# A change to a kernel

A Trainium2 kernel in raw Bass. Each change is traced through the code before it is run; then its result is given, and at the end why.

## The inputs

From the reference program:

~~~python
kernel_name = 'mk_gnn_resnorm_d4_gnn_r64_7ea0d1'
~~~

The reference program's inputs, by name, type and shape:

~~~text
x: float32 [100000, 128]
src: int32 [25000]
dst: int32 [25000]
edge_attr3_10x16: float32 [25000, 10, 16]
edge_weight: float32 [25000]
L0_gnn_W1: float32 [128, 160]
L0_gnn_b1: float32 [128]
L0_gnn_W2: float32 [128, 128]
L0_gnn_b2: float32 [128]
L1_gnn_W_self: float32 [128, 128]
L1_gnn_b_self: float32 [128]
L1_gnn_W_neigh: float32 [128, 128]
L1_gnn_b_neigh: float32 [128]
L2_gnn_w_s: float32 [128, 128]
L2_gnn_w_n: float32 [128, 128]
L3_gnn_W1: float32 [3, 128, 256]
L3_gnn_b1: float32 [256]
L3_gnn_W2: float32 [3, 256, 128]
L3_gnn_b2: float32 [128]
~~~

## The kernel

This version passes the check below. Parts that the changes do not touch are left out, as marked.

~~~python
from contextlib import ExitStack
import concourse.bass as bass
from concourse import mybir
F32 = mybir.dt.float32
F16 = mybir.dt.float16
I32 = mybir.dt.int32
U8 = mybir.dt.uint8
ALU = mybir.AluOpType
ACT = mybir.ActivationFunctionType
P = 128
NODES = 100000
EDGES = 25000
ATTR = 160
HID = 256
TILES = -(-EDGES // P)
QUADS = TILES // 4
SLOTS = TILES * P
FULL = EDGES // P
# ... lines 19 to 21 left out
PAD = 1 << 20
BINS = -(-NODES // P)
EPS = 1e-5
RING = 4
assert TILES == 4 * QUADS and QUADS % 2 == 1 and BLOCKS % 2 == 0
class Turn:
    def __init__(self, c):
        self.c, self.b, self.r = c, c & 1, c % RING
    def less(self, k):
        return Turn(self.c - k)
    def lin(self, scale, add=0):
        return scale * self.c + add
    def inside(self, n):
        return 0 <= self.c < n
class Signal:
    def __init__(self, sem, per, turns):
        self.sem, self.per, self.start, at = sem, per, {}, 0
# ... lines 39 to 41 left out
    def value(self, p, g, back=0, k=None):
        return g.less(back).lin(self.per[p], self.start[p] + (self.per[p] if k is None else k))
    def wait(self, eng, p, g, back=0, k=None):
        if g.c >= back:
            eng.wait_ge(self.sem, self.value(p, g, back, k))
class Transfer:
    def __init__(self, sems, n, turns):
        self.sems, self.n, self.start, self.end = sems, n, {}, {}
        at = [0] * len(sems)
        for p in n:
            self.start[p] = tuple(at)
            at = [a + 16 * n[p] * len(range(j, turns[p], len(sems))) for j, a in enumerate(at)]
# ... lines 54 to 56 left out
    def wait(self, eng, p, g, back=0):
        if g.c >= back:
            g = g.less(back)
            j = g.c % len(self.sems)
            eng.wait_ge(self.sems[j], self.start[p][j] + 16 * self.n[p] * (g.c // len(self.sems) + 1))
# ... lines 62 to 67 left out
def gnn_kernel(nc, x, src, dst, attr, ew, W1, b1, W2, b2, Wself, bself, Wneigh, bneigh, ws, wn, G1, gb1, G2, gb2, out):
    ctx = ExitStack()
    with ctx:
        def sb(name, shape, dt=F32):
            return ctx.enter_context(nc.sbuf_tensor(name, shape, dt))
        def sem(name):
            return ctx.enter_context(nc.semaphore(name))
# ... lines 75 to 84 left out
        def quad_of(t, g, half=0):
# ... lines 86 to 92 left out
        dst_col, ew_col, lap_w, mask, winv = (sb(n, [P, TILES]) for n in ("dst_col", "ew_col", "lap_w", "mask", "winv"))
# ... lines 94 to 98 left out
        ident, center, half_center, ones, A1, wn_c, ws_sb, wn_sb, W1Ta, W2T = (
            sb(n, [P, P]) for n in ("ident", "center", "half_center", "ones", "A1", "wn_c", "ws_sb", "wn_sb", "W1Ta", "W2T"))
# ... lines 101 to 104 left out
        c0h, b1c, b2h, gb2_row = (sb(n, [P, P]) for n in ("c0h", "b1c", "b2h", "gb2_row"))
        gb1_row = sb("gb1_row", [P, HID])
        gb1_col = sb("gb1_col", [P, 2])
# ... lines 108 to 110 left out
        xin, y0, y1, u2, x3, x3b, outb = (sb(n, [P, 2, 4, P]) for n in ("xin", "y0", "y1", "u2", "x3", "x3b", "outb"))
        yTa, yTb, yTc = (sb(n, [P, 4, P]) for n in ("yTa", "yTb", "yTc"))
        y3 = sb("y3", [P, 2, 4, P])
        hT = sb("hT", [P, 2, 4, P])
        rows, hb = sb("rows", [P, RING, 4, HID]), sb("hb", [P, 2, 4, HID])
# ... lines 116 to 122 left out
        xe, oe = (sb(n, [P, RING, 4, P]) for n in ("xe", "oe"))
        agg_a, agg_b, gb_in = x3, x3b, y0
        hTs = (hT, u2)
        pre_in = (y0, x3b)
        ps = ctx.enter_context(nc.psum_tensor("ps", [P, 8, 512], F32))
        def bank(n):
# ... lines 129 to 141 stand in the diff
        def transfer(name, at_once=2, **n):
            return Transfer([sem(f"{name}_{j}") for j in range(at_once)], n, turns)
        x_gathered = transfer("x_gathered", tgt0=4, src0=4)
        attr_in = transfer("attr_in", RING, tgt0=1)
        out_scattered = transfer("out_scattered", RING, LU=4)
        x_in = transfer("x_in", nodes=1)
        xe_in = transfer("xe_in", RING, L1=1, L2=1, T1=1, LH=1, LU=1)
        pre_arrived = transfer("pre_arrived", T2=1)
        x3_in = transfer("x3_in", LU=1)
        rows_in = transfer("rows_in", RING, L1=4, L2=4, T1=4, T2=4, LH=4, LU=4)
# ... lines 152 to 155 left out
        oe_st = transfer("oe_st", RING, L1=1, L2=1, T1=1, T2=1, LH=1)
        more_st = transfer("more_st", src0=1, T1=1, T2=1, LH=1)
        x3_st = transfer("x3_st", src0=1)
        h_st = transfer("h_st", src0=1)
        y0_made = signal("y0_made", "src0 nodes")
        x3_made = signal("x3_made", "src0 nodes")
        x3b_made = signal("x3b_made", "nodes")
        bn0, mv0, rs0, y1_made = (signal(n, "src0 nodes") for n in ("bn0", "mv0", "rs0", "y1_made"))
        u2_made, bn2, mv2, tv2, rs2 = (signal(n, "src0 nodes") for n in ("u2_made", "bn2", "mv2", "tv2", "rs2"))
        y3_made, bn3, mv3, rs3, off3_made, looked_up = (
            signal(n, "nodes") for n in ("y3_made", "bn3", "mv3", "rs3", "off3_made", "looked_up"))
        x1_made, rs1, x2_made, h_biased = (signal(n, "src0") for n in ("x1_made", "rs1", "x2_made", "h_biased"))
        same_made, ew_put, ws_turned, ws_taken, ws_max = (
# ... lines 169 to 175 stand in the diff
        out_made = signal("out_made", "tgt0 nodes L1 L2 LH LU")
        pre_added = signal("pre_added", "T2")
        y0T_kept, sd0, y1T_kept, squared, x3T_kept, sd2 = (
            signal(n, "src0 nodes") for n in ("y0T_kept", "sd0", "y1T_kept", "squared", "x3T_kept", "sd2"))
        sd1, h_kept = signal("sd1", "src0"), signal("h_kept", "src0 T2")
        sd3 = signal("sd3", "nodes")
        hidden = signal("hidden", {"nodes": 2, "T2": 1})
        softplus, ln_e = signal("softplus", {"tgt0": 3}), signal("ln_e", "tgt0")
        sd_e = signal("sd_e", "tgt0 L1 L2 LU")
# ... lines 185 to 191 stand in the diff
        summed = signal("summed", {p: 1 for p in AGG})
        turned = signal("turned", "L1 L2 T1 LU")
        lap_turned = signal("lap_turned", "T1")
        first_product = signal("first_product", "tgt0 T1 T2")
        product = signal("product", "tgt0 L1 L2 T2 LH")
        h_turned = signal("h_turned", "T2")
# ... lines 198 to 203 stand in the diff
        def skip(eng, p):
            enter(eng, p)
            leave(eng)
        def leave(eng):
# ... lines 208 to 210 left out
        def cols(t, n, dt=F32):
            v = flat(t)[:, n * TILES:(n + 1) * TILES]
            return v if dt == F32 else v.bitcast(dt)
        src_i, dst_i, nxt_i, t_i, s_i = (cols(xin, n, I32) for n in range(5))
        a_src, b_src, a_dst, b_dst, rep = (cols(y0, n) for n in range(5))
        v_tile, v_lane, src_f, nxt_f = (cols(y1, n) for n in range(4))
        s2_i, t_f, has = cols(outb, 0, I32), cols(outb, 1), cols(outb, 2)
        hot = hb[:].rearrange("p a k d -> p (a k d)").bitcast(F16)
        hot_bin = [[hot[:, (2 * b + j) * BINS:(2 * b + j + 1) * BINS] for j in range(2)] for b in range(2)]
        hot_lane = [[hot[:, 4 * BINS + (3 * b + j) * P:4 * BINS + (3 * b + j + 1) * P] for j in range(3)] for b in range(2)]
        iotas = y3[:, 0].rearrange("p k d -> p (k d)").bitcast(F16)
        iota_bin, iota_lane = iotas[:, 0:BINS], iotas[:, BINS:BINS + P]
        table = rows[:].rearrange("p a k d -> p (a k d)")[:, 0:2 * BINS].rearrange("p (n c) -> p n c", c=2)
        raw_G1 = flat(x3)[:, 0:3 * HID].rearrange("p (n d) -> p n d", n=3)
        raw_G2 = flat(x3b)[:, 0:6 * P].rearrange("p (n d) -> p n d", n=6)
        raw = yTa[:].rearrange("p k d -> p (k d)")
# ... lines 227 to 233 stand in the diff
        def _(sp):
            def load(dst_ap, src_ap):
                sp.dma_start(dst_ap, src_ap).then_inc(loaded, 16)
            def row(v):
# ... lines 238 to 247 stand in the diff
                load(raw_Wn, Wneigh)
                load(ws_sb[:, :], ws)
                load(wn_sb[:, :], wn)
                load(raw_G1, G1.rearrange("n p d -> p n d"))
                load(raw_G2, G2.rearrange("n (j p) d -> p (n j) d", p=P))
                for t, s in ((b1_col, b1), (bs_col, bself), (bn_col, bneigh)):
                    load(t[:, :], s.rearrange("(p a) -> p a", a=1))
                load(gb1_col[:, :], gb1.rearrange("(j p) -> p j", p=P))
                load(b2h[:, :], row(b2).to_broadcast([P, P]))
                load(gb2_row[:, :], row(gb2).to_broadcast([P, P]))
                load(gb1_row[:, :], row(gb1).to_broadcast([P, HID]))
# ... lines 259 to 263 left out
            sp.wait_ge(loaded, 16 * LOADS)
            sp.wait_ge(tables_st, 48)
            leave(sp)
            def edge_pass(p, state=None, store=None):
                def state_load(g):
                    if state is None or not g.inside(QUADS):
                        return
                    if p in ("L1", "T1"):
                        turned.wait(sp, p, g, back=RING)
                    if p == "L2":
                        step.wait(sp, p, g, back=RING)
                    if p == "LH":
                        out_made.wait(sp, p, g, back=RING)
                    if p == "LU":
                        step.wait(sp, p, g, back=RING, k=2)
                    sp.dma_start(xe[:, g.r], quad_of(state, g)).then_inc(xe_in.of(g), 16)
                def more_load(g):
# ... lines 281 to 285 left out
                    if p == "LU":
                        step.wait(sp, p, g, back=2, k=3)
                        sp.dma_start(gb_in[:, g.b], quad_of(state3, g)).then_inc(x3_in.of(g), 16)
                def turn(g):
# ... lines 290 to 296 left out
                    elif p == "T2":
                        near_kept.wait(sp, p, g)
# ... lines 299 to 302 left out
                    if p == "T1":
                        pre_kept.wait(sp, p, g)
                        sp.dma_start(one(h_pre, g), hb[:, g.b].rearrange("p k d -> p (k d)")).then_inc(more_st.of(g), 16)
                    if p == "T2":
                        h_kept.wait(sp, p, g)
                        sp.dma_start(quad_of(state_h, g), hb[:, g.b]).then_inc(more_st.of(g), 16)
                    if p == "LH":
                        u_kept.wait(sp, p, g)
                        sp.dma_start(quad_of(lap2, g), y1[:, g.b]).then_inc(more_st.of(g), 16)
                enter(sp, p)
                for c in range(3):
                    state_load(Turn(c))
                more_load(Turn(0))
                run_turns(QUADS, LATE[p], turn)
                if store is not None:
                    oe_st.wait_all(sp, p)
                if p in more_st.n:
                    more_st.wait_all(sp, p)
                leave(sp)
            def attr_load(g):
                if not g.inside(QUADS):
                    return
                summed.wait(sp, "tgt0", g, back=RING)
                if g.c == QUADS - 1:
                    v = attr[(QUADS - 1) * 512:FULL * P, :].rearrange("(k p) d -> p k d", p=P)
                    sp.dma_start(rows[:, g.r, 0:3, 0:ATTR], v).then_inc(attr_in.of(g), 16)
                    sp.wait_ge(zeroed, 1)
                    sp.dma_start(rows[0:REST, g.r, 3, 0:ATTR], attr[FULL * P:EDGES, :]).then_inc(tail_in, 16)
                else:
                    v = attr[0:(QUADS - 1) * 512, :].rearrange("(q k p) d -> q p k d", p=P, k=4)
                    sp.dma_start(rows[:, g.r, :, 0:ATTR], one(v, g)).then_inc(attr_in.of(g), 16)
            def dst_load(g):
                if not g.inside(QUADS):
                    return
                same_made.wait(sp, "tgt0", g, back=2)
                lo, hi = max(512 * g.c - 1, 0), min(512 * g.c + 512, EDGES)
                at = lo - (512 * g.c - 1)
# ... lines 340 to 347 stand in the diff
                out_made.wait(sp, "tgt0", g)
                sp.dma_start(quad_of(state1, g), outb[:, g.b]).then_inc(out_st.of(g), 16)
# ... lines 350 to 356 stand in the diff
            def src0_turn(g):
                for signal_, g_, t, buf, tr in ((x1_made, g, state1, outb, out_st), (x2_made, g.less(1), state2, x3b, more_st),
                                                (x3_made, g.less(2), state3, x3, x3_st), (h_kept, g.less(4), state_h, hb, h_st)):
                    if g_.inside(QUADS):
# ... lines 361 to 364 left out
            for tr in (out_st, more_st, x3_st, h_st):
# ... lines 366 to 371 left out
            def nodes_turn(g):
                x_load(g.less(-2))
                g5 = g.less(5)
# ... lines 375 to 380 left out
            x_load(Turn(0))
            x_load(Turn(1))
# ... lines 383 to 393 left out
        def _(pool):
            gp = nc.gpsimd
            gp.memset(zeros[:, :], 0.0).then_inc(pstep, 1)
# ... lines 397 to 399 left out
            gp.memset(ones[:, :], 1.0).then_inc(pstep, 1)
            for n, v in enumerate((EPS / 4, EPS, EPS * EPS, 0.5)):
                gp.memset(consts[:, n:n + 1], v)
            pool.wait_ge(pstep, 2)
            gp.affine_select(out=ident[:, :], in_=ident[:, :], compare_op=ALU.not_equal, fill=1.0, base=0,
                             pattern=[[-1, P]], channel_multiplier=1).then_inc(pstep, 1)
            gp.iota(rows_of_src[:, :], pattern=[[512, QUADS], [1, 4]], base=SLOTS, channel_multiplier=4)
            gp.iota(rows_of_lap[:, :], pattern=[[0, TILES]], base=SLOTS, channel_multiplier=1)
            gp.iota(s2_i, pattern=[[1, TILES]], base=1, channel_multiplier=0)
            gp.iota(s_i, pattern=[[0, TILES]], base=0, channel_multiplier=1)
            gp.iota(flat(u2)[:, 0:BINS].bitcast(I32), pattern=[[1, BINS]], base=0, channel_multiplier=0).then_inc(pstep, 1)
            pool.wait_ge(pstep, 4)
            gp.drain().then_inc(fixed, 1)
            leave(pool)
            def gather(p, g, table_, index, dest, at, width, arrived, waits):
                for s, back in waits:
                    s.wait(pool, p, g, back=back)
                for k in range(4):
                    c = 4 * g.c + k
                    gp.indirect_dma_start(out=dest[:, at, k, 0:width], out_offset=None, in_=table_,
# ... lines 420 to 422 left out
            def put_weights(g):
                if not g.inside(QUADS):
                    return
                summed.wait(pool, "tgt0", g, back=RING)
# ... lines 427 to 435 stand in the diff
            put_weights(Turn(1))
            run_turns(QUADS, 0, tgt0_turn)
            leave(pool)
            def make_y0(p, g):
# ... lines 440 to 444 left out
                gp.tensor_tensor(y0[:, g.b], xin[:, g.b], all4(c0h[:, :]), ALU.add).then_inc(y0_made.sem, 1)
            def row_pass(p, n, meanwhile):
                def turn(g):
                    next_, g2, g3 = g.less(-1), g.less(2), g.less(3)
                    if next_.inside(n):
                        make_y0(p, next_)
                    if p == "nodes" and g3.inside(n):
                        x3_made.wait(pool, p, g3)
                        y3_made.wait(pool, p, g3, back=2)
                        gp.tensor_tensor(x3b[:, g3.b], x3[:, g3.b], all4(gb2_row[:, :]), ALU.add).then_inc(x3b_made.sem, 1)
                    meanwhile(g)
                    if g2.inside(n):
# ... lines 457 to 459 left out
                        for k in range(4):
                            i = gp.tensor_scalar(x3[:, g2.b, k, :], u2[:, g2.b, k, :], negm[:, g2.b, k:k + 1],
# ... lines 462 to 496 left out
            edge_pass("T2", lap1, rows_of_lap)
            edge_pass("LH", state_h, rows_of_src, HID)
            def last_turn(g):
                if g.less(-LEAD).inside(QUADS):
                    gather("LU", g.less(-LEAD), lap2, rows_of_lap, rows, g.less(-LEAD).r, P, rows_in, [(summed, RING)])
                g = g.less(LATE["LU"])
                if not g.inside(QUADS):
                    return
                out_made.wait(pool, "LU", g)
                for k in range(4):
                    c = 4 * g.c + k
                    gp.indirect_dma_start(out=out, in_=oe[:, g.r, k, :], in_offset=None, bounds_check=NODES - 1,
# ... lines 509 to 512 left out
            enter(pool, "LU")
            for c in range(LEAD):
                gather("LU", Turn(c), lap2, rows_of_lap, rows, c, P, rows_in, [])
            run_turns(QUADS, LATE["LU"], last_turn)
            out_scattered.wait_all(pool, "LU")
        @block.vector
        def _(dve):
            v = nc.vector
            links = [0]
            def link(i):
# ... lines 523 to 537 stand in the diff
            link(v.tensor_copy(iota_lane, flat(u2)[:, 0:P].bitcast(I32)))
            v.tensor_tensor(mask[:, :], src_f, dst_col[:, :], ALU.not_equal)
            link(v.tensor_tensor(rep, dst_col[:, :], nxt_f, ALU.not_equal))
            v.tensor_tensor(v_tile, v_tile, rep, ALU.mult)
            v.tensor_tensor(v_lane, v_lane, rep, ALU.mult)
            link(v.tensor_scalar(t_f, rep, -float(PAD), float(PAD), ALU.mult, ALU.add))
            v.tensor_tensor(out_row[:, :], t_f, dst_col[:, :], ALU.add)
            for ids, a, b in ((src_i, a_src, b_src), (dst_i, a_dst, b_dst)):
# ... lines 546 to 549 left out
            v.tensor_scalar(src_g[:, :], src_f, float(NODES - 1), None, ALU.min)
            link(v.tensor_scalar(dst_g[:, :], dst_col[:, :], float(NODES - 1), None, ALU.min))
            for j, ids in enumerate((src_g, dst_g)):
                v.tensor_scalar(t_i, ids[:, :], 7, None, ALU.logical_shift_right)
                link(v.tensor_scalar(s_i, ids[:, :], P - 1, None, ALU.bitwise_and))
                link(v.scalar_tensor_tensor(look_idx[:, :, j], s_i, float(BINS), t_i, ALU.mult, ALU.add))
            v.drain().then_inc(vstep, 1)
            def one_hot(g):
# ... lines 558 to 561 left out
                v.tensor_scalar(bin_s, iota_bin, a_src[:, c], None, ALU.is_equal)
                v.tensor_scalar(bin_d, iota_bin, a_dst[:, c], None, ALU.is_equal)
                v.tensor_scalar(lane_s, iota_lane, b_src[:, c], mask[:, c], ALU.is_equal, ALU.mult)
                v.tensor_scalar(lane_t, iota_lane, b_dst[:, c], v_tile[:, c], ALU.is_equal, ALU.mult)
# ... lines 566 to 571 stand in the diff
            v.tensor_copy(Gm1[:, :], raw_G1[:, 1, :])
            v.tensor_scalar(G2x2[:, :], raw_G1[:, 2, :], 2.0, None, ALU.mult)
            v.tensor_tensor(V02[:, :, :], raw_G2[:, 0:2, :], raw_G2[:, 4:6, :], ALU.subtract)
            v.tensor_copy(V12[:, :, 0:P], raw_G2[:, 2:4, :])
            v.tensor_scalar(V12[:, :, P:HID], raw_G2[:, 4:6, :], 2.0, None, ALU.mult)
            link(v.tensor_tensor(bs_col[:, :], bs_col[:, :], bn_col[:, :], ALU.add))
            v.tensor_scalar(bcol, ones[:, :], bs_col[:, :], None, ALU.mult)
            v.tensor_scalar(b2h[:, :], b2h[:, :], 0.5, None, ALU.mult)
            dve.wait_ge(astep, 1)
            link(v.scalar_tensor_tensor(sp_col[:, :], b1_col[:, :], 0.0, sp_col[:, :], ALU.max, ALU.add))
            v.tensor_scalar(spb, ones[:, :], sp_col[:, :], None, ALU.mult)
            dve.wait_ge(tstep, 2)
            v.tensor_copy(W1Ta[:, :], bank(6)[:, 0, :])
            v.tensor_copy(W1Tb[0:32, :], ps[0:32, 6, P:2 * P])
            v.tensor_copy(W2T[:, :], bank(6)[:, 2, :])
            v.scalar_tensor_tensor(Bm, bank(6)[:, 3, :], 0.5, ident[:, :], ALU.mult, ALU.add).then_inc(vstep, 1)
            dve.wait_ge(tstep, 3)
            v.tensor_copy(BtC, bank(7)[:, 0, :]).then_inc(vstep, 1)
            v.tensor_copy(wn_c[:, :], bank(7)[:, 1, :])
            v.tensor_copy(b1c[:, :], bank(7)[:, 2, :])
            link(v.scalar_tensor_tensor(c0h[:, :], bank(7)[:, 3, :], 0.5, b2h[:, :], ALU.mult, ALU.add))
            dve.wait_ge(tstep, 4)
            v.tensor_copy(A1[:, :], bank(6)[:, 0, :])
            for lo, n, bk in ((0, 512, 0), (512, BINS - 512, 1)):
                v.tensor_copy(table[:, lo:lo + n, 1], ps[:, 4 + bk, 0:n])
                v.tensor_scalar(flat(x3)[:, lo:lo + n], ps[:, bk, 0:n], 1.0, None, ALU.max)
# ... lines 598 to 608 left out
            def edge_pass(p):
                two = carried.per[p] == 2
                def mark_same(g):
                    if not g.inside(QUADS):
                        return
                    if g.c == QUADS - 1:
                        same_made.wait(dve, p, g, back=2)
                        v.memset(dst_in[:, g.b, 1 + EDGES - 512 * g.c:513], PAD).then_inc(padded, 1)
# ... lines 617 to 620 left out
                def carry(g):
                    summed.wait(dve, p, g)
                    if p in ("L1", "L2", "LH"):
                        product.wait(dve, p, g, back=2)
                    elif p == "LU":
                        turned.wait(dve, p, g, back=2)
                    else:
                        first_product.wait(dve, p, g, back=2)
# ... lines 629 to 646 left out
                def norm(g):
# ... lines 648 to 655 left out
                    else:
                        (out_scattered if p == "LU" else oe_st).wait(dve, p, g, back=RING)
# ... lines 658 to 662 left out
                def stepped(i, g, k):
                    i.then_inc(step.sem, 1)
                    step.wait(dve, p, g, k=k)
                def turn(g):
                    g1 = g.less(1)
                    if p == "tgt0" and g1.inside(QUADS):
                        first_product.wait(dve, p, g1)
                        softplus_made.wait(dve, p, g1, back=1)
                        v.tensor_scalar(hT[:, 1], bank(5), b1_col[:, :], 0.0, ALU.add, ALU.max).then_inc(softplus_in.sem, 1)
                        ws_turned.wait(dve, p, g1)
                        ws_max.wait(dve, p, g1, back=1)
                        v.tensor_scalar(tmpv[:, 0, :], ps[:, 4, 0:4], 1.0, None, ALU.max).then_inc(ws_taken.sem, 1)
                    if g.inside(QUADS):
                        carry(g)
                    if p == "T2" and g.inside(QUADS):
                        first_product.wait(dve, p, g)
                        pre_arrived.wait(dve, p, g)
                        h_turned.wait(dve, p, g, back=2)
                        v.tensor_tensor(flat(hTs[g.b]), ps[:, 6:8, :].rearrange("p n c -> p (n c)"), flat(pre_in[g.b]), ALU.add)\
                            .then_inc(pre_added.sem, 1)
                    if p == "tgt0" and g1.inside(QUADS):
                        ws_taken.wait(dve, p, g1)
                        v.reciprocal(winv[:, 4 * g1.c:4 * g1.c + 4], tmpv[:, 0, :]).then_inc(ws_max.sem, 1)
                    if g.less(LATE[p]).inside(QUADS):
                        finish(g.less(LATE[p]))
                    if p == "tgt0":
                        mark_same(g.less(-1))
                    if p == "tgt0" and g1.inside(QUADS):
                        softplus_in.wait(dve, p, g1)
                        softplus.wait(dve, p, g1, k=3)
                        product.wait(dve, p, g1, back=1)
                        v.tensor_tensor(yTa[:, :, :], hT[:, 0], hT[:, 1], ALU.add).then_inc(softplus_made.sem, 1)
                    if bn_e.per.get(p) and g.less(LATE[p]).inside(QUADS):
                        norm(g.less(LATE[p]))
                def finish(g):
                    if p == "tgt0":
                        product.wait(dve, p, g)
                        stepped(v.scalar_tensor_tensor(y3[:, 0], bank(6), 0.5, all4(b2h[:, :]), ALU.mult, ALU.add), g, 1)
                        x_gathered.wait(dve, p, g)
# ... lines 702 to 714 stand in the diff
                        stepped(v.scalar_tensor_tensor(y1[:, g.b], bank(5), 0.0, xe[:, g.r], ALU.max, ALU.add), g, 1)
                        moments(g)
                    elif p == "LU":
                        x3_in.wait(dve, p, g)
                        stepped(v.tensor_tensor(gb_in[:, g.b], gb_in[:, g.b], all4(gb2_row[:, :]), ALU.add), g, 1)
                        xe_in.wait(dve, p, g)
                        stepped(v.tensor_tensor(gb_in[:, g.b], gb_in[:, g.b], xe[:, g.r], ALU.add), g, 2)
                        turned.wait(dve, p, g)
                        stepped(v.tensor_tensor(y1[:, g.b], bank(4), gb_in[:, g.b], ALU.add), g, 3)
                        moments(g)
                    elif p == "LH":
                        product.wait(dve, p, g)
                        xe_in.wait(dve, p, g)
                        oe_st.wait(dve, p, g, back=RING)
                        v.tensor_tensor(oe[:, g.r], bank(6), xe[:, g.r], ALU.add).then_inc(out_made.sem, 1)
                enter(dve, p)
                if p == "tgt0":
                    mark_same(Turn(0))
                run_turns(QUADS, LATE[p], turn)
# ... lines 734 to 743 left out
            def row_pass(p, n):
                nodes = p == "nodes"
                def turn(g):
# ... lines 747 to 794 left out
                    if i4:
# ... lines 796 to 798 left out
                        v.tensor_tensor(y3[:, g4.b], bank(7), x3b[:, g4.b], ALU.add).then_inc(y3_made.sem, 1)
# ... lines 800 to 811 left out
                    if i1:
# ... lines 813 to 815 left out
                        v.scalar_tensor_tensor(tmpv[:, g1.b, :], ssum[:, g1.b, :], EPS / P, mv[:, 1, g1.b, :, 1],
                                               ALU.mult, ALU.add).then_inc(tv2.sem, 1)
                        if not nodes:
# ... lines 819 to 821 left out
                            more_st.wait(dve, p, g1, back=2)
# ... lines 823 to 825 left out
                    if i3 and not nodes:
                        h_made.wait(dve, p, g3)
                        h_st.wait(dve, p, g3, back=2)
                        v.tensor_tensor(hb[:, g3.b], wide(5), all4(gb1_row[:, :]), ALU.add).then_inc(h_biased.sem, 1)
# ... lines 830 to 855 left out
        def _(act):
            a = nc.scalar
            act.wait_ge(fixed, 1)
            act.wait_ge(loaded, 16 * LOADS)
# ... lines 860 to 863 left out
            a.activation(sp_col[:, :], sp_col[:, :], ACT.Ln, scale=0.5, bias=HALF).then_inc(astep, 1)
# ... lines 865 to 867 left out
            def keep(p, g, kept, made, free, out_ap, bk):
# ... lines 869 to 871 left out
                a.activation(out_ap, bank(bk), ACT.Copy).then_inc(kept.sem, 1)
            def root(p, g, s, made, out_ap, in_ap, bias, scale=1.0):
                made.wait(act, p, g)
                a.activation(out_ap, in_ap, ACT.Sqrt, scale=scale, bias=bias).then_inc(s.sem, 1)
            def edge_pass(p, weight=None):
                width = HID if p == "LH" else P
                def weigh(g):
                    if weight is None or not g.inside(QUADS):
                        return
                    rows_in.wait(act, p, g)
                    for k in range(4):
                        c = 4 * g.c + k
                        i = a.activation(rows[:, g.r, k, 0:width], rows[:, g.r, k, 0:width], ACT.Copy, scale=weight[:, c:c + 1])
                    i.then_inc(weighed.sem, 1)
                def softplus_of(g):
                    softplus_in.wait(act, p, g)
                    softplus_made.wait(act, p, g, back=1)
                    a.activation(hT[:, 0], bank(5), ACT.Abs, bias=b1_col[:, :]).then_inc(softplus.sem, 1)
# ... lines 890 to 892 left out
                    a.activation(hT[:, 0], hT[:, 0], ACT.Ln, scale=0.5, bias=HALF).then_inc(softplus.sem, 1)
                def root_of(g):
                    mv_e.wait(act, p, g)
                    a.activation(sd[:, 0, g.b, :], mv[:, 0, g.b, :, 1], ACT.Ln, bias=EPS4).then_inc(ln_e.sem, 1)
                    ln_e.wait(act, p, g)
                    out_made.wait(act, p, g, back=2)
# ... lines 899 to 905 stand in the diff
                            softplus_of(g1)
                        if g2.inside(QUADS):
                            root_of(g2)
# ... lines 909 to 914 stand in the diff
                        a.activation(oe[:, g1.r], bank(5), ACT.Copy).then_inc(near_kept.sem, 1)
                        h_turned.wait(act, p, g1)
                        more_st.wait(act, p, g1, back=2)
# ... lines 918 to 928 stand in the diff
                        oe_st.wait(act, p, g1, back=RING)
                        for k in range(4):
                            i = a.activation(oe[:, g1.r, k, :], y1[:, g1.b, k, :], ACT.Copy, scale=rs[:, 0, g1.b, k:k + 1])
                        i.then_inc(out_made.sem, 1)
                def take(g):
                    if p in ("L1", "L2"):
                        keep(p, g, turned_kept, turned, [(product, 1)], yTa[:, :, :], 4)
                    if p == "T1":
                        keep(p, g, turned_kept, turned, [(first_product, 1)], yTa[:, :, :], 4)
# ... lines 938 to 949 stand in the diff
                    if p == "LH":
                        product.wait(act, p, g)
                        more_st.wait(act, p, g, back=2)
                        a.activation(y1[:, g.b], bank(7), ACT.Copy).then_inc(u_kept.sem, 1)
# ... lines 954 to 956 left out
                weigh(Turn(0))
                weigh(Turn(1))
                run_turns(QUADS, LATE[p], turn)
                leave(act)
            edge_pass("tgt0")
            def row_pass(p, n):
                nodes = p == "nodes"
                def turn(g):
                    g1, g2, g3, g4, g5 = (g.less(k) for k in (1, 2, 3, 4, 5))
                    if g.inside(n):
                        keep(p, g, y0T_kept, y0_turned, [(p1_made, 1)], yTa[:, :, :], 0)
# ... lines 968 to 983 left out
                    if g1.inside(n):
# ... lines 985 to 990 left out
                        if not nodes:
                            squared.wait(act, p, g1)
                            a.activation(sd[:, 1, g1.b, :], ssum[:, g1.b, :], ACT.Sqrt, scale=1.0 / P, bias=EPS1)\
                                .then_inc(sd1.sem, 1)
                    if g4.inside(n) and not nodes:
                        h_biased.wait(act, p, g4)
                        a.activation(hb[:, g4.b], hb[:, g4.b], ACT.Relu).then_inc(h_kept.sem, 1)
                    if nodes and g5.inside(n):
                        off3_made.wait(act, p, g5)
                        out_st.wait(act, p, g5, back=2)
                        for k in range(4):
                            i = a.activation(outb[:, g5.b, k, :], y3[:, g5.b, k, :], ACT.Identity,
                                             bias=off3[:, g5.b, k:k + 1], scale=rs[:, 3, g5.b, k:k + 1])
# ... lines 1004 to 1010 left out
            edge_pass("L1", ew_col)
            edge_pass("L2")
            for p in ("T1", "T2", "LH", "LU"):
                edge_pass(p, lap_w)
        @block.tensor
# ... lines 1016 to 1022 stand in the diff
                (bin_s, bin_d), (lane_s, lane_t, lane_l) = hot_bin[g.b], hot_lane[g.b]
                for bk, lanes, bins in ((0, lane_s, bin_s), (2, lane_t, bin_d), (4, lane_l, bin_d)):
                    for j, (lo, n) in enumerate(((0, 512), (512, BINS - 512))):
                        i = t.matmul(ps[:, bk + j, 0:n], lanes, bins[:, lo:lo + n], start=first, stop=last)
                i.then_inc(counted, 1)
# ... lines 1028 to 1033 stand in the diff
            t.transpose(bank(6)[:, 3, :], raw_Ws, ident[:, :]).then_inc(tstep, 1)
            pe.wait_ge(vstep, V_WEIGHTS)
            t.matmul(bank(7)[:, 0, :], Bm, center[:, :], start=True, stop=True)
            t.matmul(bank(7)[:, 1, :], raw_Wn, half_center[:, :], start=True, stop=True)
            t.matmul(bank(7)[:, 2, :], bcol, half_center[:, :], start=True, stop=True)
# ... lines 1039 to 1042 left out
            def turn4(p, g, s, source, bk):
                for k in range(4):
                    i = t.transpose(bank(bk)[:, k, :], source[:, k, :], ident[:, :])
                i.then_inc(s.sem, 1)
            def edge_pass(p):
                def sums(g):
                    if not g.inside(QUADS):
                        return
                    if p == "tgt0":
                        attr_in.wait(pe, p, g)
                        ew_put.wait(pe, p, g)
                        if g.c == QUADS - 1:
                            pe.wait_ge(zeroed, 1)
                            pe.wait_ge(tail_in, 16)
                    else:
                        (rows_in if p == "L2" else weighed).wait(pe, p, g)
                    carried.wait(pe, p, g, back=2)
                    for k in range(4):
                        i = t.transpose(bank(g.b)[:, k, :], rows[:, g.r, k, 0:P], ident[:, :])
                        if p == "tgt0":
                            i = t.transpose(ps[0:33, 2 + g.b, k * P:(k + 1) * P], rows[:, g.r, k, P:ATTR + 1], ident[:, :])
                        if p == "LH":
                            i = t.transpose(bank(2 + g.b)[:, k, :], rows[:, g.r, k, P:HID], ident[:, :])
                    i.then_inc(summed.sem, 1)
                def first(g):
                    q = [agg_a[:, g.b, k, :] for k in range(4)]
                    carried.wait(pe, p, g)
                    if p == "tgt0":
                        softplus.wait(pe, p, g, back=1, k=1)
                        t.matmul(ps[:, 5, :], W1Ta[:, :], agg_a[:, g.b].rearrange("p k d -> p (k d)"), start=True, stop=False)
                        t.matmul(ps[:, 5, :], W1Tb[:, :], agg_b[0:33, g.b].rearrange("p k d -> p (k d)"),
                                 start=False, stop=True).then_inc(first_product.sem, 1)
                        ws_taken.wait(pe, p, g, back=1)
                        for k in range(4):
# ... lines 1077 to 1088 stand in the diff
                        step.wait(pe, p, g, back=1)
                        for k in range(4):
                            t.matmul(bank(5)[:, k, :], yTa[:, k, :], ws_sb[:, :], start=True, stop=False)
                            i = t.matmul(bank(5)[:, k, :], q[k], wn_sb[:, :], start=False, stop=True)
                        i.then_inc(product.sem, 1)
# ... lines 1094 to 1104 stand in the diff
                        step.wait(pe, p, g, back=1)
                        turn4(p, g, turned, agg_a[:, g.b], 4)
                    if p == "T2":
                        pre_added.wait(pe, p, g, back=1)
                        for j in range(2):
                            i = t.matmul(ps[:, 6 + j, :], G2x2[:, j * P:(j + 1) * P], agg_a[:, g.b].rearrange("p k d -> p (k d)"),
                                         start=True, stop=True)
                        i.then_inc(first_product.sem, 1)
                    if p == "LH":
# ... lines 1114 to 1120 left out
                        i.then_inc(product.sem, 1)
                def second(g):
                    if p == "tgt0":
                        softplus_made.wait(pe, p, g)
                        step.wait(pe, p, g, back=1, k=1)
                        for k in range(4):
                            i = t.matmul(bank(6)[:, k, :], yTa[:, k, :], W2T[:, :], start=True, stop=True)
                        i.then_inc(product.sem, 1)
                    if p == "T2":
                        hidden.wait(pe, p, g)
                        near_kept.wait(pe, p, g, back=1)
# ... lines 1132 to 1134 left out
                        i.then_inc(product.sem, 1)
# ... lines 1136 to 1230 left out
~~~

## The check

Each version is built for the chip and then run in the instruction-level simulator with its race detector on. The run must end, and the outputs must be finite and agree with the reference within bounds. A version can fail by a data race, a semaphore race, a deadlock, NaN or inf, wrong values, a read of memory that it has not written, or a refusal by the build. The simulator fills memory that was never written with NaN and refuses most reads of bytes that still belong to an earlier tile.

## Change 1, to the kernel above

~~~diff
--- before.py
+++ after.py
@@ -129,13 +129,15 @@
             return ps[:, n, :].rearrange("p (k d) -> p k d", k=4)
         def wide(n):
             return ps[:, n:n + 2, :].rearrange("p n (k d) -> p (n k) d", d=HID)
+        SELF, NEIGH = (5, 3), (7, 6)
+        HALVES = ((6, 7), (3, 5))
         def all4(row):
             return row.unsqueeze(1).to_broadcast([P, 4, row.shape[1]])
         turns = {"tgt0": QUADS, "src0": QUADS, "nodes": BLOCKS, "index": 0, "L1": QUADS, "L2": QUADS, "T1": QUADS,
                  "T2": QUADS, "LH": QUADS, "LU": QUADS}
         PASSES = list(turns)
         AGG = ["tgt0", "L1", "L2", "T1", "T2", "LH", "LU"]
-        LATE = {"tgt0": 2, "L1": 1, "L2": 1, "T1": 0, "T2": 1, "LH": 1, "LU": 1}
+        LATE = {"tgt0": 2, "L1": 1, "L2": 1, "T1": 1, "T2": 1, "LH": 1, "LU": 1}
         def signal(name, per):
             per = per if isinstance(per, dict) else {p: 1 for p in per.split()}
             return Signal(sem(name), per, turns)
@@ -169,7 +171,7 @@
             signal(n, "tgt0") for n in ("same_made", "ew_put", "ws_turned", "ws_taken", "ws_max"))
         weighed = signal("weighed", "L1 T1 T2 LH LU")
         carried = signal("carried", {p: 2 if p in ("tgt0", "LH") else 1 for p in AGG})
-        step = signal("step", {"tgt0": 2, "L1": 1, "L2": 1, "LU": 3})
+        step = signal("step", {"tgt0": 2, "L1": 2, "L2": 1, "LU": 3})
         softplus_in, softplus_made = signal("softplus_in", "tgt0"), signal("softplus_made", "tgt0")
         bn_e, mv_e = signal("bn_e", "tgt0 L1 L2 LU"), signal("mv_e", "tgt0 L1 L2 LU")
         rs_e = signal("rs_e", "L1 L2 LU")
@@ -185,7 +187,7 @@
         turned_kept = signal("turned_kept", "L1 L2 T1")
         u_kept = signal("u_kept", "LH")
         lap_kept, pre_kept = signal("lap_kept", "T1"), signal("pre_kept", "T1")
-        near_kept, self_kept = signal("near_kept", "T2"), signal("self_kept", "L1")
+        near_kept = signal("near_kept", "T2")
         y0_turned, p1_made, y1_turned, p2_made, x3_turned, h_made = (
             signal(n, "src0 nodes") for n in ("y0_turned", "p1_made", "y1_turned", "p2_made", "x3_turned", "h_made"))
         p3_made = signal("p3_made", "nodes")
@@ -198,6 +200,7 @@
         loaded, pads, zeroed, tables_st, fixed, vstep, tstep, astep, pstep, alink, dlink, roots_in, hots, counted = (
             sem(n) for n in ("loaded", "pads", "zeroed", "tables_st", "fixed", "vstep", "tstep", "astep", "pstep",
                              "alink", "dlink", "roots_in", "hots", "counted"))
+        edges_in, as_float, listed, lanes_made = (sem(n) for n in ("edges_in", "as_float", "listed", "lanes_made"))
         seam, padded = sem("seam"), sem("padded")
         def enter(eng, p):
             eng.wait_ge(seam, 5 * (PASSES.index(p) + 1))
@@ -227,7 +230,10 @@
         raw_W1, raw_W2, raw_Ws = raw[:, 0:ATTR], raw[:, ATTR:ATTR + P], raw[:, ATTR + P:ATTR + 2 * P]
         raw_Wn, Bm, BtC, bcol = (yTb[:, n, :] for n in range(4))
         spb, = (yTc[:, n, :] for n in range(1))
-        LOADS = 23
+        wide_rows = rows[:].rearrange("p a k d -> p (a k d)")
+        staged, staged_f = (wide_rows[:, n * 1024:(n + 1) * 1024].rearrange("p (a j d) -> p a j d", a=4, j=2) for n in range(2))
+        lists = [ps[:, 6 + a // 2, (a % 2) * TILES:(a % 2 + 1) * TILES] for a in range(4)]
+        LOADS, EDGE_LOADS = 15, 12
         V_COLS, V_WEIGHTS, V_BTC, V_TABLE = 1, 2, 3, 4
         block = ctx.enter_context(nc.Block())
         @block.sync
@@ -238,10 +244,12 @@
                 return v.rearrange("(a n) -> a n", a=1)
             with nc.allow_non_contiguous_dma("edge lists with an edge per partition; columns of biases"):
                 sp.wait_ge(pads, 1)
-                for t, s, n in ((src_i, src, EDGES), (dst_i, dst, EDGES), (nxt_i, dst[1:EDGES], EDGES - 1),
-                                (ew_col, ew, EDGES)):
-                    load(t[:, 0:FULL], s[0:FULL * P].rearrange("(t p) -> p t", p=P))
-                    load(t[0:n - FULL * P, FULL:TILES], s[FULL * P:n].rearrange("(p t) -> p t", t=1))
+                for a, v, n in ((0, src, EDGES), (1, dst, EDGES), (2, dst[1:EDGES], EDGES - 1), (3, ew, EDGES)):
+                    v = v.bitcast(F32) if a < 3 else v
+                    for part, at, rows_, wide_ in ((0, 0, P, P), (1, P * P, FULL - P, P), (1, FULL * P, 1, n - FULL * P)):
+                        p0 = FULL - P if rows_ == 1 else 0
+                        sp.dma_start(staged[p0:p0 + rows_, a, part, 0:wide_],
+                                     v[at:at + rows_ * wide_].rearrange("(t p) -> t p", p=wide_)).then_inc(edges_in, 16)
                 load(raw_W1, W1)
                 load(raw_W2, W2)
                 load(raw_Ws, Wself)
@@ -340,8 +348,8 @@
                 sp.dma_start(dst_in[:, g.b, at:at + hi - lo], row(dst[lo:hi]).to_broadcast([P, hi - lo]))\
                     .then_inc(dst_arrived.of(g), 16)
             def tgt0_turn(g):
+                attr_load(g.less(-3))
                 dst_load(g.less(-2))
-                attr_load(g.less(-1))
                 g = g.less(LATE["tgt0"])
                 if not g.inside(QUADS):
                     return
@@ -350,7 +358,8 @@
             enter(sp, "tgt0")
             dst_load(Turn(0))
             dst_load(Turn(1))
-            attr_load(Turn(0))
+            for c in range(3):
+                attr_load(Turn(c))
             run_turns(QUADS, LATE["tgt0"], tgt0_turn)
             out_st.wait_all(sp, "tgt0")
             leave(sp)
@@ -427,9 +436,10 @@
                 gp.tensor_copy(rows[:, g.r, :, ATTR:ATTR + 1], ew_col[:, 4 * g.c:4 * g.c + 4].unsqueeze(2))\
                     .then_inc(ew_put.sem, 1)
             def tgt0_turn(g):
-                if g.c == QUADS - 1:
-                    summed.wait(pool, "tgt0", g, back=RING)
-                    gp.memset(rows[:, g.r, 3, 0:ATTR], 0.0).then_inc(zeroed, 1)
+                if g.c == QUADS - 4:
+                    last = g.less(-3)
+                    summed.wait(pool, "tgt0", last, back=RING)
+                    gp.memset(rows[:, last.r, 3, 0:ATTR], 0.0).then_inc(zeroed, 1)
                 gather("tgt0", g, x, dst_g, xin, g.b, P, x_gathered, [(step, 2)])
                 put_weights(g.less(-2))
             put_weights(Turn(0))
@@ -523,15 +533,20 @@
                 links[0] += 1
                 i.then_inc(dlink, 1)
                 dve.wait_ge(dlink, links[0])
-            for t in (src_i, dst_i, nxt_i):
-                v.memset(t, PAD)
-            v.memset(ew_col[:, :], 0.0)
+            v.memset(staged[:, 0:3, :, :].bitcast(I32), PAD)
+            v.memset(staged[:, 3, :, :], 0.0)
             v.memset(dst_in[:, 0, 0:1], -1).then_inc(pads, 1)
             dve.wait_ge(fixed, 1)
-            dve.wait_ge(loaded, 16 * LOADS)
-            v.tensor_copy(src_f, src_i)
-            v.tensor_copy(dst_col[:, :], dst_i)
-            v.tensor_copy(nxt_f, nxt_i)
+            dve.wait_ge(edges_in, 16 * EDGE_LOADS)
+            v.tensor_copy(staged_f[:, 0:3, :, :], staged[:, 0:3, :, :].bitcast(I32))
+            v.tensor_copy(staged_f[:, 3, :, :], staged[:, 3, :, :]).then_inc(as_float, 1)
+            dve.wait_ge(listed, 1)
+            v.tensor_copy(src_f, lists[0])
+            v.tensor_copy(src_i, lists[0])
+            v.tensor_copy(dst_col[:, :], lists[1])
+            v.tensor_copy(dst_i, lists[1])
+            v.tensor_copy(nxt_f, lists[2])
+            v.tensor_copy(ew_col[:, :], lists[3])
             v.tensor_copy(v_tile, s2_i)
             v.tensor_copy(v_lane, s_i)
             v.tensor_copy(iota_bin, flat(u2)[:, 0:BINS].bitcast(I32))
@@ -566,6 +581,7 @@
                 v.tensor_scalar(lane_l, iota_lane, b_dst[:, c], v_lane[:, c], ALU.is_equal, ALU.mult)\
                     .then_inc(hots, 1)
             run_turns(TILES, 0, one_hot)
+            dve.wait_ge(loaded, 16 * LOADS)
             v.tensor_scalar(center[:, :], ident[:, :], 1.0, -1.0 / P, ALU.mult, ALU.add)
             v.tensor_scalar(half_center[:, :], ident[:, :], 0.5, -0.5 / P, ALU.mult, ALU.add)
             v.tensor_tensor(G02[:, :], raw_G1[:, 0, :], raw_G1[:, 2, :], ALU.subtract)
@@ -702,13 +718,15 @@
                         stepped(v.tensor_tensor(y1[:, g.b], y3[:, 0], xin[:, g.b], ALU.add), g, 2)
                         moments(g)
                     elif p == "L1":
-                        self_kept.wait(dve, p, g)
+                        own, near = SELF[g.b], NEIGH[g.b]
+                        product.wait(dve, p, g)
+                        stepped(v.tensor_tensor(y3[:, 0], bank(own), all4(b1c[:, :]), ALU.add), g, 1)
                         out_made.wait(dve, p, g, back=2)
                         for k in range(4):
                             c = 4 * g.c + k
-                            i = v.scalar_tensor_tensor(y1[:, g.b, k, :], bank(7)[:, k, :], winv[:, c:c + 1], y3[:, g.b, k, :],
+                            i = v.scalar_tensor_tensor(y1[:, g.b, k, :], bank(near)[:, k, :], winv[:, c:c + 1], y3[:, 0, k, :],
                                                        ALU.mult, ALU.add)
-                        stepped(i, g, 1)
+                        stepped(i, g, 2)
                         moments(g)
                     elif p == "L2":
                         product.wait(dve, p, g)
@@ -899,7 +917,7 @@
                     a.activation(rs[:, 0, g.b, :], sd[:, 0, g.b, :], ACT.Exp, scale=-0.5).then_inc(sd_e.sem, 1)
                 def turn(g):
                     g1, g2 = g.less(1), g.less(2)
-                    if p not in ("L1", "LU"):
+                    if p not in ("T1", "LU"):
                         weigh(g.less(-2))
                     if p == "tgt0":
                         if g1.inside(QUADS):
@@ -909,6 +927,15 @@
                         return
                     if g.inside(QUADS):
                         take(g)
+                    if p == "T1":
+                        weigh(g.less(-2))
+                    if p == "T1" and g1.inside(QUADS):
+                        first_product.wait(act, p, g1)
+                        more_st.wait(act, p, g1, back=2)
+                        half = hb[:, g1.b].rearrange("p k d -> p (k d)").rearrange("p (j c) -> p j c", j=2)
+                        for j in range(2):
+                            i = a.activation(half[:, j, :], ps[:, HALVES[g1.b][j], :], ACT.Identity, bias=gb1_col[:, j:j + 1])
+                        i.then_inc(pre_kept.sem, 1)
                     if p == "T2" and g1.inside(QUADS):
                         product.wait(act, p, g1)
                         oe_st.wait(act, p, g1, back=RING)
@@ -918,11 +945,7 @@
                         a.activation(hb[:, g1.b], wide(2), ACT.Copy).then_inc(h_kept.sem, 1)
                     if p in sd_e.per and g1.inside(QUADS):
                         root(p, g1, sd_e, mv_e, sd[:, 0, g1.b, :], mv[:, 0, g1.b, :, 1], EPS1)
-                    if p == "L1" and g.inside(QUADS):
-                        product.wait(act, p, g)
-                        step.wait(act, p, g, back=2)
-                        a.activation(y3[:, g.b], bank(5), ACT.Copy).then_inc(self_kept.sem, 1)
-                    if p in ("L1", "LU"):
+                    if p == "LU":
                         weigh(g.less(-2))
                     if p == "L1" and g1.inside(QUADS):
                         rs_e.wait(act, p, g1)
@@ -938,12 +961,6 @@
                         lap_turned.wait(act, p, g)
                         oe_st.wait(act, p, g, back=RING)
                         a.activation(oe[:, g.r], bank(2), ACT.Copy).then_inc(lap_kept.sem, 1)
-                        first_product.wait(act, p, g)
-                        more_st.wait(act, p, g, back=2)
-                        half = hb[:, g.b].rearrange("p k d -> p (k d)").rearrange("p (j c) -> p j c", j=2)
-                        for j in range(2):
-                            i = a.activation(half[:, j, :], ps[:, 6 + j, :], ACT.Identity, bias=gb1_col[:, j:j + 1])
-                        i.then_inc(pre_kept.sem, 1)
                     if p == "T2":
                         pre_added.wait(act, p, g)
                         a.activation(flat(hTs[g.b]), flat(hTs[g.b]), ACT.Relu).then_inc(hidden.sem, 1)
@@ -1016,7 +1033,11 @@
         def _(pe):
             t = nc.tensor
             pe.wait_ge(fixed, 1)
-            pe.wait_ge(loaded, 16 * LOADS)
+            pe.wait_ge(as_float, 1)
+            for a in range(4):
+                t.transpose(lists[a][:, 0:P], staged_f[:, a, 0, :], ident[:, :])
+                i = t.transpose(lists[a][:, P:TILES], staged_f[0:TILES - P, a, 1, :], ident[0:TILES - P, 0:TILES - P])
+            i.then_inc(listed, 1)
             def count_tile(g):
                 first, last = (g.c == c for c in (0, TILES - 1))
                 pe.wait_ge(hots, g.lin(1, 1))
@@ -1028,6 +1049,7 @@
             pe.wait_ge(vstep, V_COLS)
             run_turns(TILES, 0, count_tile)
             t.drain().then_inc(tstep, 1)
+            pe.wait_ge(loaded, 16 * LOADS)
             t.transpose(bank(6)[:, 0, :], raw_W1[:, 0:P], ident[:, :])
             t.transpose(ps[0:32, 6, P:2 * P], raw_W1[:, P:ATTR], ident[:, :])
             t.transpose(bank(6)[:, 2, :], raw_W2, ident[:, :])
@@ -1077,12 +1099,12 @@
                             i = t.matmul(ps[:, 4, k:k + 1], agg_b[32:33, g.b, k, :], ones[32:33, 0:1], start=True, stop=True)
                         i.then_inc(ws_turned.sem, 1)
                     if p == "L1":
+                        own, near = SELF[g.b], NEIGH[g.b]
                         turned_kept.wait(pe, p, g)
-                        step.wait(pe, p, g, back=1)
-                        t.matmul(ps[:, 5, :], ones[0:1, :], b1c[0:1, :].unsqueeze(1).to_broadcast([1, 4, P]), start=True, stop=False)
-                        for k in range(4):
-                            t.matmul(bank(5)[:, k, :], yTa[:, k, :], A1[:, :], start=False, stop=k == 3)
-                            i = t.matmul(bank(7)[:, k, :], q[k], wn_c[:, :], start=True, stop=True)
+                        step.wait(pe, p, g, back=2)
+                        for k in range(4):
+                            t.matmul(bank(own)[:, k, :], yTa[:, k, :], A1[:, :], start=True, stop=True)
+                            i = t.matmul(bank(near)[:, k, :], q[k], wn_c[:, :], start=True, stop=True)
                         i.then_inc(product.sem, 1)
                     if p == "L2":
                         turned_kept.wait(pe, p, g)
@@ -1094,11 +1116,11 @@
                     if p == "T1":
                         lap_kept.wait(pe, p, g, back=1)
                         turn4(p, g, lap_turned, agg_a[:, g.b], 2)
-                        pre_kept.wait(pe, p, g, back=1)
+                        pre_kept.wait(pe, p, g, back=2)
                         turned_kept.wait(pe, p, g)
                         for j in range(2):
                             for n, (w, r) in enumerate(((Gm1, agg_a[:, g.b]), (G02, yTa[:, :, :]))):
-                                i = t.matmul(ps[:, 6 + j, :], w[:, j * P:(j + 1) * P], r.rearrange("p k d -> p (k d)"),
+                                i = t.matmul(ps[:, HALVES[g.b][j], :], w[:, j * P:(j + 1) * P], r.rearrange("p k d -> p (k d)"),
                                              start=n == 0, stop=n == 1)
                         i.then_inc(first_product.sem, 1)
                     if p == "LU":
~~~

### Trace

1. Hunks in order.
 - SELF (5,3), NEIGH (7,6) and HALVES ((6,7),(3,5)) name PSUM banks; LATE["T1"] goes 0→1.
 - `step` has 2 per L1 turn; `self_kept` is gone.
 - New semaphores are `edges_in`, `as_float`, `listed`, `lanes_made`.
 - `staged` and `staged_f` lie in `rows`; `lists` lie in banks 6 and 7; LOADS is 15, EDGE_LOADS 12.
 - SP loads the edge lists as contiguous rows.
 - tgt0 attr loads run three turns ahead; the pool memset moves to turn QUADS-4.
 - DVE setup copies through `lists`; its `loaded` wait moves down.
 - DVE L1 `finish` adds b1c itself.
 - ACT: `weigh` is reordered, T1 `pre_kept` comes one turn late, and the L1 copy is removed.
 - PE: list transposes, L1 and T1 products use alternating banks.

2. Sizes. TILES=196, FULL=195, QUADS=49, REST=40. `staged` takes floats 0..1023 of 4096 in `rows`, viewed as 4×2×128; `staged_f` takes 1024..2047. Each `lists` entry is 196 columns, two per bank, so 392 of 512.

3. Edge loads. Per array: [0:16384] into partitions 0..127 part 0; [16384:24960], 67 rows, into partitions 0..66 part 1; then 40 (39 for dst[1:]) elements into partition 67, since p0=195-128. That is 3×4=12 DMAs, matching 16*12. The shifted list ends at 24960+39=24999, its length. LOADS: W1, W2, Ws, Wn, ws, wn, G1, G2, three column biases, gb1_col, b2h, gb2_row, gb1_row = 15, and 23-8=15 agrees.

4. Is any unwritten byte read? Both memsets cover all of `staged`; the `pads` increment sits on the last DVE memset and SP waits for it before the DMAs. The two copies fill all of `staged_f`. PE waits `fixed` (ident) and `as_float`. Transposes write columns 0..127, and 128..195 from 68 partitions with a 68×68 identity. Every list column is written, with PAD (0.0 for ew) in lanes past the end as before. Integers up to 2^20 are below 2^24, so the fp32 conversion is exact, and ew passes as fp32. No gap remains.

5. Could lists be overwritten early? PE counting writes banks 0..5 after vstep≥1, and that increment comes from the DVE drain after the list reads. Bank 6 is reused only later. The `table` write over `rows` follows `listed`, so PE has finished reading `staged_f`. `nxt_i` is no longer written in the set-up; its printed reader was the nxt_f copy, now from lists[2]. `src_i` and `dst_i` are written as I32 from PSUM reads, legal for VectorE, and a link precedes their use. `ew_col` is read by Pool only after the tgt0 seam.

6. Does anything read a weight before `loaded`? DVE waits for it before `center`, and PE before `raw_W1`. The one-hots use y0, y1, y3, hb and mask, none of which the 15 loads target. ACT keeps its wait. Lines 546-549 are left out, but deal with the ids.

7. tgt0 loads. At SP turn c, `attr_load(c+3)` waits summed(c-1) and writes slot (c+3)%4=(c-1)%4, which is free then. The preload fills slots 0, 1, 2; turn 0 loads 3; turn 1 loads 4 after summed(0); turn 45 loads 48 after summed(44). Each attr_in semaphore is reused only after PE consumed its previous load.

8. Can SP and Pool lock at 45? SP waits `zeroed`; Pool memsets at its turn 45 after summed(44). That sum needs attr 44 (SP turn 41), ew_put 44 (Pool turn 42) and carried(42). DVE by turn 43 finishes 41, needing x_gathered(41) from Pool turn 41; dst loads through 46 and stores through 42 have been issued by SP. Everything is behind both queues, so summed(44) arrives. The memset covers block 3 of slot 0, and the SP main load covers blocks 0..2; the tail DMA follows `zeroed`. No overlap.

9. L1 banks. g=0: own 5, near 7; g=1: 3 and 6; g=2: 5 and 7 again after `step.wait(back=2)`, whose default k is now 2, so both DVE reads of g=0 have finished. Sums use 0 and 1, turning uses 4; 2+g.b belongs to tgt0 and LH. No two of these uses share a bank. Last turn 48 reuses 5, 7 after step(46).

10. L1 values. bcol has bs[p] in every column, so bcol.T @ half_center gives identical rows, and `b1c` is a full 128-partition copy. `all4(b1c)` therefore equals the old broadcast matmul. Each k slice has start=True, stop=True and nothing accumulates afterwards, so a cleared bit elsewhere in the bank costs nothing (the Trainium skill's PSUM page: bits clear, data stays).

11. L1 buffers. y3[:, 0] is single. Step 1 writes it, `stepped` waits for it, step 2 reads it, and DVE waits for step 2 before the next turn. y1[:, g.b] waits out_made(g-2). The second operation has one PSUM tensor input. The same-engine hazard is closed by the `stepped` waits.

12. Waits removed with `self_kept`: ACT loses product(g) and step(g-2). yTa is still guarded by `(product, 1)`, oe by oe_st, and sd by the rs_e waits of earlier turns. ACT now weighs g+2 first; rows_in(g+2) needs summed(g-2), whose weighed came turns earlier. No cycle arises.

13. T1. PE writes HALVES[b] after pre_kept(g-2); ACT writes pre(g-1) at turn g. Banks 6, 7 then 3, 5 avoid 0, 1, 2, 4. yTa waits first_product(g-1). ACT's hb[:, g1.b] waits more_st(g-3), which SP issues at its turn g-2. At the end, turn 49 handles pre(48) and LATE=1 gives that turn. The SP line selecting the late g is left out, but T2 with LATE 1 uses the same body. take(49) and weigh are guarded by `inside`.

14. Does weigh(g+2) after take(g) starve PE in T1? The earlier L1 order had weigh(g+2) after product(g), so the printed order of that pass shows sums(g+2) not needed before first(g). The PE turn body itself is left out. take(g) needs lap_turned(g), which needs weighed(g), from ACT turn g-2. It flows.

15. Weighing. No printed line gives a fault. The riskiest new access is the L1 rewrite of banks 5/7 and 3/6 against DVE reads; `step.wait(pe, p, g, back=2)` with per=2 closes it. The residual doubt is in the left-out turn bodies affected by LATE["T1"]. The forecast is a pass.

Verdict before the run: it passes the check (chance of passing: 83 in 100).

### Result

The version passed the check. It also gave the right result on a Trainium2 chip.

## Why change 1 passed

A near version deadlocked:

~~~text
DeadlockException: Deadlock detected!
simulate(): machine quiescent with 6 timeline(s) still parked — deadlock:
  Core 0: SP waits for PL, PL waits for DVE, DVE waits for SP.
  Core 0: SP is stuck at I-362 (DMACopy, kernel.py:338): zeroed (Sem211) is 0 and must be >= 1. PL I-3798 (Memset, kernel.py:441) would add 1, but comes 8 instructions after I-3786, where PL is stuck.
  Core 0: PL is stuck at I-3786 (RegisterMove, just before kernel.py:428): step (Sem170) is 90 and must be >= 92. DVE I-17035 (TensorScalarPtr, kernel.py:715) would add 1, but comes 17 instructions after I-17007, where DVE is stuck; 301 more instructions would add to it.
[cut]
~~~

From that version to this one:

~~~diff
--- before.py
+++ after.py
@@ -437,7 +437,8 @@
                     .then_inc(ew_put.sem, 1)
             def tgt0_turn(g):
-                if g.c == QUADS - 1:
-                    summed.wait(pool, "tgt0", g, back=RING)
-                    gp.memset(rows[:, g.r, 3, 0:ATTR], 0.0).then_inc(zeroed, 1)
+                if g.c == QUADS - 4:
+                    last = g.less(-3)
+                    summed.wait(pool, "tgt0", last, back=RING)
+                    gp.memset(rows[:, last.r, 3, 0:ATTR], 0.0).then_inc(zeroed, 1)
                 gather("tgt0", g, x, dst_g, xin, g.b, P, x_gathered, [(step, 2)])
                 put_weights(g.less(-2))
~~~

The place most exposed is the end of `tgt0`. `attr_load(g.less(-3))` makes SP load quad 48 in its turn 45, and that load stops at `sp.wait_ge(zeroed, 1)` before `dst_load(g.less(-2))` issues quad 47.

The near version kept the memset at `g.c == QUADS - 1`, Pool turn 48. Its message shows the ring. SP waits for `zeroed`, and Pool waits for `step` to go from 90 to 92. With two steps per turn, that is the `(step, 2)` wait of gather 47, which needs DVE to finish quad 45. DVE waits for SP. The message does not print DVE's wait. It is likely the arrival of dst quad 47, in `mark_same(g.less(-1))` of DVE turn 46, after `finish` of quad 44 brought `step` to 90.

The passing version uses `if g.c == QUADS - 4:` with `last = g.less(-3)`, so the memset comes in Pool turn 45, before that turn's gather. It needs summed(44) and the earlier gather 44, which needs step(42). DVE reaches both with dst quads up to 46, issued by SP turn 44. Slot 48 % 4 = 0 is the same slot as quad 44, and `summed.wait(pool, "tgt0", last, back=RING)` guards it. The rule, from the code and the message, is that a queue stopped on a wait issues nothing behind it.

The trace in hindsight. The forecast was right. Step 8 decided it: it put the memset at Pool turn 45, the SP load at turn 45, and showed that summed(44) needs only work already issued. It left out that Pool must first pass gather 44, which needs step(42); DVE gives that in turn 44, so the conclusion stands.

Step 15 named the L1 banks as the riskiest access, while the near run shows the `zeroed` wait was the fragile place.

Steps 6, 13 and 14 partly rested on left-out lines: the ids, the SP choice of the late turn, and the PE turn body. For this version, the pass and the right chip result settle the doubt in steps 14 and 15 about T1 with LATE 1.

To carry over. When a load is issued more turns ahead and waits on another engine's one-off increment, move the turn of that increment too. Then check that the increment needs nothing the stopped queue would have issued behind the wait.
